# A change to a kernel

A Trainium2 kernel in raw Bass. Each change is traced through the code before it is run; then its result is given, and at the end why.

## The inputs

From the reference program:

~~~python
kernel_name = 'mk_recurrent_d1_jaxref_r4_60df3b'
~~~

The reference program's inputs, by name, type and shape:

~~~text
L0_attn_x: float32 [8, 512, 256]
L0_attn_w_q: float32 [256, 256]
L0_attn_w_k: float32 [256, 256]
L0_attn_w_v: float32 [256, 256]
L0_ffn_wqkv: float32 [2, 256, 1536]
L0_ffn_q_scale: float32 [2, 64]
L0_ffn_k_scale: float32 [2, 64]
L0_ffn_wo: float32 [2, 512, 256]
L0_ffn_ln_g: float32 [2, 256]
L0_ffn_ln_b: float32 [2, 256]
L0_ffn_w1: float32 [2, 256, 1364]
L0_ffn_b1: float32 [2, 1364]
L0_ffn_w2: float32 [2, 682, 256]
L0_ffn_b2: float32 [2, 256]
~~~

## The kernel

This version passes the check below. Parts that the changes do not touch are left out, as marked.

~~~python
from contextlib import ExitStack
import numpy as np
import concourse.bass as bass
from concourse import mybir
ALU = mybir.AluOpType
ACT = mybir.ActivationFunctionType
AX = mybir.AxisListType
F32 = mybir.dt.float32
F32R = mybir.dt.float32r
BF16 = mybir.dt.bfloat16
P = 128
B, N, D = 8, 512, 256
TT = N // P
KD = D // P
HEADS, DH = 8, 64
INNER = HEADS * DH
HID = int(D * 4 * 2 / 3)
# ... lines 18 to 25 left out
XW = 2 * (N + 4)
X1 = N + 4
NLE = "natural_log_exp_and_others"
def ge(engine, sem, value):
    if not isinstance(value, int) or value > 0:
        engine.wait_ge(sem, value)
def at(ap, i):
    return ap[:, bass.ds(i, 1)]
def x_view(xT, b):
    return xT[:, bass.ds(b, 1), 0:2 * X1].rearrange("p b (k c) -> p (b k) c", k=KD)[:, :, 0:N]
def h_view(xT, b):
    return xT[:, bass.ds(b, 1), 0:2 * (X1 - 1)].rearrange("p b (k c) -> p (b k) c", k=KD)[:, :, 0:N]
def spread(ap, n):
    return ap.unsqueeze(2).broadcast_to([ap.shape[0], ap.shape[1], n, ap.shape[2]])
def along(ap, n):
    return ap.unsqueeze(2).broadcast_to([ap.shape[0], ap.shape[1], n])
# ... lines 42 to 47 left out
class Weights:
    def __init__(self, ctx, nc, io):
        def sb(name, shape, dt=F32):
            return ctx.enter_context(nc.sbuf_tensor("w_" + name, shape, dt))
        self.io = io
        self.wq_hi = sb("wq_hi", [P, KD, 3 * INNER], F32R)
        self.wq_lo = sb("wq_lo", [P, KD, 3 * INNER], F32R)
        self.w1_hi = sb("w1_hi", [P, KD, W1T * P], F32R)
        self.w1_lo = sb("w1_lo", [P, KD, W1T * P], F32R)
        self.wo = sb("wo", [P, INNER // P, D])
        self.w2 = sb("w2", [P, HT, D])
# ... lines 59 to 67 left out
        self.S = {n: ctx.enter_context(nc.semaphore("w_" + n)) for n in names}
# ... lines 69 to 71 left out
    def load_w1(self, sp, layer, stage):
        w1 = self.io["w1"][layer].rearrange("(k p) n -> p k n", p=P)
        sp.wait_ge(self.S["w1pad"], layer + 1)
        for s in range(2):
            sp.dma_start(stage[:, :, s * HFULL * P:(s + 1) * HFULL * P], w1[:, :, s * HID:s * HID + HFULL * P]).then_inc(self.S["w1_in"], 16)
            c = 2 * HFULL * P + s * GATE0
            sp.dma_start(stage[:, :, c:c + HREM], w1[:, :, s * HID + HFULL * P:(s + 1) * HID]).then_inc(self.S["w1_in"], 16)
# ... lines 79 to 105 left out
    def high_wqkv(self, act, layer, stage, k):
        act.wait_ge(self.S[f"wq_in{k}"], 16 * (layer + 1))
        act.activation(self.wq_hi[:, k, :], stage[:, k, :], ACT.Copy).then_inc(self.S["wq_hi"], 1)
    def high_w1(self, act, layer, stage, k):
        act.wait_ge(self.S["w1_in"], 64 * (layer + 1))
        act.wait_ge(self.S["small"], self.SMALL)
        act.activation(self.w1_hi[:, k, :], stage[:, k, :], ACT.Copy, scale=self.gcol[:, layer, k:k + 1]).then_inc(self.S["w1_hi"], 1)
    def low_wqkv(self, dve, layer, stage, k):
        dve.wait_ge(self.S["wq_hi"], KD * layer + k + 1)
        dve.tensor_tensor(self.wq_lo[:, k, :], stage[:, k, :], self.wq_hi[:, k, :].bitcast(F32), ALU.subtract).then_inc(self.S["wq_lo"], 1)
    def low_w1(self, dve, layer, stage, k):
        dve.wait_ge(self.S["w1_hi"], KD * layer + k + 1)
        dve.scalar_tensor_tensor(out=self.w1_lo[:, k, :], in0=stage[:, k, :], scalar=self.gcol[:, layer, k:k + 1],
                                 in1=self.w1_hi[:, k, :].bitcast(F32), op0=ALU.mult, op1=ALU.subtract).then_inc(self.S["w1_lo"], 1)
# ... lines 120 to 129 left out
def attention_block(nc, io, W, xT, ident, identb, epsc):
    ctx = ExitStack()
    with ctx:
        def sb(name, shape, dt=F32):
            return ctx.enter_context(nc.sbuf_tensor(name, shape, dt))
        def pb(name):
            return ctx.enter_context(nc.psum_tensor(name, [P, 512], F32))
# ... lines 137 to 146 stand in the diff
        cosT, sinT, x_in = (tables[:, j * TT * D:(j + 1) * TT * D].rearrange("p (t d) -> p t d", t=TT) for j in range(3))
        stage1 = tables[:, 0:KD * W1T * P].rearrange("p (k n) -> p k n", k=KD)
        scl = sb("a_scl", [P, LAYERS, 2, DH])
        scls = sb("a_scls", [P, LAYERS, 2, DH])
        maskT = sb("a_mask", [P, N], BF16)
        stats = sb("a_stats", [P, TT, 6])
        mv = sb("a_mv", [P, TT, 2])
        spare = sb("a_spare", [P, 1])
        lnv = sb("a_lnv", [P, TT])
        rstd = sb("a_rstd", [P, TT])
        xn = sb("a_xn", [P, TT, D])
        hhi = sb("a_hhi", [P, KD, N], F32R)
        hlo = sb("a_hlo", [P, KD, N], F32R)
        raw = sb("a_raw", [P, 2, QKW])
        t2 = sb("a_t2", [P, 2, QKW])
        rot = sb("a_rot", [P, TT, QKW])
        V = sb("a_v", [P, TT, D])
        QK = sb("a_qk", [P, 2 * KD, N])
        Pr = sb("a_p", [P, TT, N])
        PT = sb("a_pt", [P, TT, N])
        mx = sb("a_mx", [P, TT])
        nb = sb("a_nb", [P, TT])
        sums = sb("a_sums", [P, TT])
        rinv = sb("a_rinv", [P, TT])
        O = sb("a_o", [P, TT, D])
        ring = [pb("a_ring0"), pb("a_ring1")]
        psT = pb("a_psT")
# ... lines 174 to 180 stand in the diff
        start_at_zero(nc, S.values())
        block = ctx.enter_context(nc.Block())
        x_v = io["x"].rearrange("b (t p) d -> b p t d", p=P)
        s_v = io["s"].rearrange("b (t p) d -> b p t d", p=P)
        scale = 1.0 / np.sqrt(D)
# ... lines 186 to 194 stand in the diff
            sp.dma_start(x_in[:, :, :], x_v[0]).then_inc(S["x_in0"], 16)
            for j, w in enumerate(("wq", "wk", "wv")):
                sp.dma_start(wraw[:, KD * j:KD * (j + 1), :], io[w].rearrange("(k p) d -> p k d", p=P)).then_inc(S["w_in"], 16)
            sp.dma_start(cosT[:, :, :], io["acos"]).then_inc(S["c_in"], 16)
            sp.dma_start(sinT[:, :, :], io["asin"]).then_inc(S["c_in"], 16)
            sp.dma_start(maskT[:, :], io["amask"]).then_inc(S["c_in"], 16)
            W.load_small(sp, scl, scls)
# ... lines 202 to 224 stand in the diff
            pool.wait_ge(S["c_in"], 48)
            pool.wait_ge(WS["small"], W.SMALL)
            for l in range(LAYERS):
                for tab, s in ((W.cosT, scl), (W.sinT, scls)):
                    rows = tab[:, l].rearrange("p t j d -> p t (j d)")
                    pool.tensor_tensor(rows, rows, s[:, l].rearrange("p j d -> p (j d)").unsqueeze(1).broadcast_to([P, TT, 2 * DH]), ALU.mult).then_inc(WS["tabs"], 1)
            def step(i, front, back):
                if front:
                    for t in range(TT):
                        ge(pool, S["proj_sb"], TILES * i + t + 1)
                        ge(pool, S["rot_done"], TT * i + t - 1)
                        src = raw[:, t % 2, :].rearrange("p (q c s) -> p q c s", q=2, s=2)
                        dst = t2[:, t % 2, :].rearrange("p (q c s) -> p q c s", q=2, s=2)
                        tab = sinT[:, t, :].rearrange("p (c s) -> p c s", s=2).unsqueeze(1).broadcast_to([P, 2, D // 2, 2])
                        pool.tensor_tensor(dst[:, :, :, 0], src[:, :, :, 1], tab[:, :, :, 0], ALU.mult).then_inc(S["t2_done"], 1)
                        pool.tensor_tensor(dst[:, :, :, 1], src[:, :, :, 0], tab[:, :, :, 1], ALU.mult).then_inc(S["t2_done"], 1)
            pipeline(pool, step)
# ... lines 242 to 252 stand in the diff
                if t < TT:
                    ge(act, S["rot_done"], TT * i + t - 1)
                    act.activation(raw[:, t % 2, :], ring[t % 2][:, :], ACT.Copy).then_inc(S["proj_sb"], 1)
                else:
                    act.activation(V[:, t - TT, :], ring[t % 2][:, 0:D], ACT.Copy).then_inc(S["proj_sb"], 1)
            def norm(i):
                ge(act, S["agg"], i + 1)
                act.activation(lnv[:, :], mv[:, :, 1], ACT.Ln, bias=epsc[:, 0:1]).then_inc(S["lnv"], 1)
                ge(act, S["lnv"], i + 1)
                act.activation(rstd[:, :], lnv[:, :], ACT.Exp, scale=-0.5).then_inc(S["rstd"], 1)
            def high(i):
# ... lines 264 to 269 stand in the diff
                act.activation(Pr[:, t, 0:w], psS[t % 2][:, 0:w], ACT.Exp, bias=nb[:, t:t + 1], scale=scale,
                               accum_out=sums[:, t:t + 1]).then_inc(S["exp_done"], 1)
            def out(i, t):
                ge(act, S["o_ps"], TT * (i - 1) + t + 1)
                ge(act, S["rinv_done"], TT * (i - 1) + t + 1)
# ... lines 275 to 288 stand in the diff
                if back:
                    softmax(i, 2)
                    out(i, 0)
                if not front:
                    W.high_wqkv(act, 0, stage_q, 1)
                if front:
                    proj(i, 1)
                if back:
                    softmax(i, 3)
                    out(i, 1)
                if front:
                    proj(i, 2)
                if back:
                    out(i, 2)
                if front:
                    proj(i, 3)
                if back:
                    out(i, 3)
                if not front:
# ... lines 308 to 325 stand in the diff
                ge(dve, S["x_in0"], 16 * (i + 1))
                for t in range(TT):
                    dve.bn_stats(stats[:, t, :], x_in[:, t, :]).then_inc(S["bn"], 1)
                ge(dve, S["bn"], TT * (i + 1))
                dve.memset(spare[:, :], 0.0)
                for t in range(TT):
                    last = dve.bn_aggr(mv[:, t, :], stats[:, t, :])
                last.then_inc(S["agg"], 1)
                ge(dve, S["rstd"], i + 1)
                for t in range(TT):
                    last = dve.tensor_scalar(xn[:, t, :], x_in[:, t, :], mv[:, t, 0:1], rstd[:, t:t + 1], ALU.subtract, ALU.mult)
                last.then_inc(S["xn"], 1)
            def low(i):
                ge(dve, S["xT_ps"], i + 1)
# ... lines 340 to 348 stand in the diff
                tab = cosT[:, t, :].unsqueeze(1).broadcast_to([P, 2, D])
                dve.tensor_tensor(r, raw[:, t % 2, :].rearrange("p (q d) -> p q d", q=2), tab, ALU.mult).then_inc(S["t1_done"], 1)
                ge(dve, S["t1_done"], TT * i + t + 1)
                ge(dve, S["t2_done"], 2 * (TT * i + t + 1))
                dve.tensor_tensor(rot[:, t, :], rot[:, t, :], t2[:, t % 2, :], ALU.add).then_inc(S["rot_done"], 1)
            def maxima(i, t):
# ... lines 355 to 360 left out
                ge(dve, S["exp_done"], TT * (i - 1) + t + 1)
                dve.reciprocal(rinv[:, t:t + 1], sums[:, t:t + 1]).then_inc(S["rinv_done"], 1)
            def p_copy(i, t):
                w = (t + 1) * P
                ge(dve, S["pT_ps"], TT * (i - 1) + t + 1)
# ... lines 366 to 372 stand in the diff
                    dve.wait_ge(S["t2_done"], 2 * TT * B)
                    dve.memset(stage1[:, :, 2 * HFULL * P:], 0.0).then_inc(WS["w1pad"], 1)
                if back:
# ... lines 376 to 384 stand in the diff
                    p_copy(i, 1)
                if front:
                    rotate(i, 0)
                if back:
                    inverse(i, 2)
                    maxima(i, 3)
                    p_copy(i, 2)
                if front:
                    rotate(i, 1)
                if back:
                    inverse(i, 3)
                    p_copy(i, 3)
                if not front:
                    for k in range(KD):
                        W.low_wqkv(dve, 0, stage_q, k)
                    for k in range(KD):
                        W.low_w1(dve, 0, stage1, k)
                    W.b1_columns(dve, 0, psT)
# ... lines 403 to 422 stand in the diff
                for k in range(KD):
                    for t in range(TT):
                        last = pe.transpose(ring[k][:, t * P:(t + 1) * P], xn[:, t, k * P:(k + 1) * P], ident[:, :])
                last.then_inc(S["xT_ps"], 1)
            def project(i, t):
                c0, w = (0, QKW) if t < TT else (QKW, D)
# ... lines 429 to 435 stand in the diff
                for k in range(KD):
                    for a, w_ in ((hhi, whi), (hhi, wlo), (hlo, whi)):
                        last = pe.matmul(ring[t % 2][:, 0:w], a[:, k, tok], w_[:, k, c0:c0 + w], start=(m == 0), stop=(m == 3 * KD - 1))
                        m += 1
# ... lines 440 to 448 stand in the diff
                ge(pe, S["qkT_sb"], TT * i)
                if t >= 2:
                    ge(pe, S["exp_done"], TT * (i - 1) + t - 1)
                pe.matmul(psS[t % 2][:, 0:w], identb[:, :], maskT[:, N - w:N], start=True, stop=False)
                for k in range(KD):
                    last = pe.matmul(psS[t % 2][:, 0:w], QK[:, k, t * P:(t + 1) * P], QK[:, KD + k, 0:w], start=False, stop=(k == KD - 1))
                last.then_inc(S["s_ps"], 1)
            def p_transposes(i, t):
# ... lines 457 to 459 left out
                for k in range(t + 1):
                    last = pe.transpose(psP[t % 2][:, k * P:(k + 1) * P], Pr[:, t, k * P:(k + 1) * P], ident[:, :])
                last.then_inc(S["pT_ps"], 1)
            def values(i, t):
                ge(pe, S["pT_sb"], TT * (i - 1) + t + 1)
                ge(pe, S["proj_sb"], TILES * i)
                if t:
                    ge(pe, S["o_sb"], TT * (i - 1) + t)
                for k in range(t + 1):
# ... lines 469 to 480 stand in the diff
                if back:
                    scores(i, 2)
                    p_transposes(i, 1)
                    values(i, 0)
                if front:
                    project(i, 1)
                if back:
                    scores(i, 3)
                    p_transposes(i, 2)
                    values(i, 1)
                if front:
                    project(i, 2)
                if back:
                    p_transposes(i, 3)
                    values(i, 2)
                if front:
                    project(i, 3)
                if back:
                    values(i, 3)
# ... lines 500 to 509 stand in the diff
    with ctx, stack:
        def sb(name, shape, dt=F32):
            return ctx.enter_context(nc.sbuf_tensor("l_" + name, shape, dt))
        def pb(name, n=1):
            return ctx.enter_context(nc.psum_tensor("l_" + name, [P, 512 * n], F32))
        def sem(name):
            return ctx.enter_context(nc.semaphore("l_" + name))
        QKW = 2 * INNER
        wq_hi, wq_lo, w1_hi, w1_lo, wo, w2 = W.wq_hi, W.wq_lo, W.w1_hi, W.w1_lo, W.wo, W.w2
        b1col, b2col = W.b1col, W.b2col
        cosT, sinT, maskT = W.cosT, W.sinT, W.maskT
        att = sb("att", [P, 2, B * TT * D])
        def part(half, quarter, quarters=1):
            return att[:, half, quarter * 2 * QKW:(quarter + quarters) * 2 * QKW]
        raw = part(0, 0).rearrange("p (a c) -> p a c", a=2)
        Pr = raw
        tmp = part(0, 1).rearrange("p (a c) -> p a c", a=2)
        sq, t2 = tmp[:, 0, :], tmp[:, 1, :]
        OT = tmp[:, :, :].rearrange("p a (b c) -> p (a b) c", c=N)
        rot = part(1, 0, 2).rearrange("p (a c) -> p a c", a=TT)
        PT = rot
# ... lines 531 to 535 left out
        hhi = sb("hhi", [P, KD, N], F32R)
        hlo = sb("hlo", [P, KD, N], F32R)
        ffn_buf = sb("ffn", [P, 6 + HT, N])
        FW = ffn_buf[:, 0:6, :]
        stage1 = FW[:, :, :].rearrange("p a b -> p (a b)")[:, 0:KD * W1T * P].rearrange("p (k n) -> p k n", k=KD)
        dF, sqF, G = FW[:, 0:2, :], FW[:, 2:4, :], FW[:, 4:6, :]
        fhi = sb("fhi", [P, KD, N], F32R)
        flo = sb("flo", [P, KD, N], F32R)
        rstdF = sb("rstdF", [P, N])
        U = ffn_buf[:, 6:6 + HT, :]
        QT = part(1, 2, 2).rearrange("p (a b c) -> p a b c", a=2, b=INNER // P)
        stage = QT[:, :, :, :].rearrange("p a b c -> p (a b c)")[:, 0:KD * 3 * INNER].rearrange("p (k n) -> p k n", k=KD)
        KT = part(0, 2).rearrange("p (b c) -> p b c", b=INNER // P)
        V = part(0, 3).rearrange("p (t c) -> p t c", t=TT)
# ... lines 550 to 553 left out
        ring = [pb("ring0"), pb("ring1")]
        psS = pb("psS", 2)
        psP = pb("psP", 2)
        psF = pb("psF", 2)
        scores_of = (psS, psF)
        down_of = (psP[:, 0:N], psS[:, 0:N])
        hidden_of = ((psF[:, 0:N], psF[:, N:2 * N]), (ring[0][:, :], ring[1][:, :]))
# ... lines 561 to 565 left out
        S = {n: sem(n) for n in names}
        start_at_zero(nc, S.values())
        WS = W.S
        xs = att[:, :, :].rearrange("p j (b t d) -> p j b t d", b=B, t=TT)
# ... lines 570 to 573 left out
        def pipeline(e, step):
            step(0, 0, None)
            with e.Fori(1, B) as i:
                step(i, 0, 0)
            step(B, 1, 0)
            with e.Fori(B + 1, 2 * B) as i:
                step(i, 1, 1)
            step(2 * B, None, 1)
        @block.sync
        def _(sp):
            sp.wait_ge(S["s_ps"], HEADS * B)
            W.load_wqkv(sp, 1, stage)
            sp.wait_ge(S["wo_ps"], B)
            W.load_wo(sp, 1)
            W.load_w1(sp, 1, stage1)
            sp.wait_ge(S["w2_ps"], KD * B)
            W.load_w2(sp, 1)
            sp.wait_ge(S["wo_ps"], LAYERS * B)
            for half in range(2):
                few = slice(half * B // 2, (half + 1) * B // 2)
# ... lines 594 to 596 left out
        def _(pool):
            def rotate(i, t, l):
                ge(pool, S["proj_sb"], 3 * (TT * i + t) + 2)
                ge(pool, S["rot_done"], TT * i + t)
                for j in range(2):
                    src = raw[:, t % 2, j * INNER:(j + 1) * INNER].rearrange("p (h s d) -> p h s d", h=HEADS, s=2)
                    dst = t2[:, j * INNER:(j + 1) * INNER].rearrange("p (h s d) -> p h s d", h=HEADS, s=2)
                    tab = sinT[:, l, t, j, :].rearrange("p (s d) -> p s d", s=2)
                    for s in range(2):
                        pool.tensor_tensor(dst[:, :, s, :], src[:, :, 1 - s, :],
                                           tab[:, s, :].unsqueeze(1).broadcast_to([P, HEADS, DH // 2]), ALU.mult).then_inc(S["t2_done"], 1)
            def scale_k(i, t):
# ... lines 609 to 611 left out
                kr = heads_of(rot[:, t, INNER:QKW], HEADS)
                pool.tensor_tensor(kr, kr, along(rn[:, t, HEADS:2 * HEADS], DH), ALU.mult).then_inc(S["k_scaled"], 1)
            def step(i, la, lf):
                attn, ffn = la is not None, lf is not None
                turn = attn and ffn and la != lf
                def normalize():
                    ge(pool, S["rstdF_done"], i)
                    pool.tensor_tensor(dF, dF, rstdF[:, :].unsqueeze(1).broadcast_to([P, KD, N]), ALU.mult).then_inc(S["hn_done"], 1)
                if ffn and la != lf:
                    normalize()
                    pool.wait_ge(S["hn_done"], i)
                if attn and la != lf:
                    ge(pool, WS["wq_lo"], KD * (la + 1))
                    pool.memset(QT[DH:P, 0, :, :], 0.0)
                    pool.memset(QT[0:DH, 1, :, :], 0.0).then_inc(S["zeroed"], 1)
                    pool.wait_ge(S["zeroed"], la + 1)
                if attn:
                    for t in range(2):
                        rotate(i, t, la)
                        scale_k(i, t)
                if ffn and la == lf:
                    normalize()
                if attn:
                    rotate(i, 2, la)
                    scale_k(i, 2)
                if ffn:
                    ge(pool, S["f_hi"], i)
                    pool.tensor_tensor(flo[:, :, :], dF, fhi[:, :, :].bitcast(F32), ALU.subtract).then_inc(S["f_lo"], 1)
                if attn:
                    rotate(i, 3, la)
                    scale_k(i, 3)
                    for h in range(HEADS):
                        ge(pool, S["rinv_done"], HEADS * i + h + 1)
                        pr = Pr[:, h % 2, :].rearrange("p (t c) -> p t c", t=TT)
                        pool.tensor_tensor(pr[:, 0, P:2 * P], pr[:, 0, P:2 * P], rinv[:, h % 2, 0:1].broadcast_to([P, P]), ALU.mult)
                        pool.tensor_tensor(pr[:, 1:TT, :], pr[:, 1:TT, :], along(rinv[:, h % 2, 1:TT], 2 * P), ALU.mult).then_inc(S["p_done"], 1)
            pipeline(pool, step)
        @block.scalar
        def _(act):
            act.preload_act_table_set(NLE)
            def copies(i, t):
                for c in range(3):
# ... lines 654 to 657 left out
                    dst = raw[:, t % 2, c * INNER:(c + 1) * INNER] if c < 2 else V[:, t, :]
                    act.activation(dst, ring[(t + c) % 2][:, :], ACT.Copy).then_inc(S["proj_sb"], 1)
# ... lines 660 to 667 left out
            def high(b, n):
                ge(act, S["proj_ps"], 3 * TT * (n - 1))
                act.activation(hhi[:, :, :], h_view(xT, b), ACT.Copy).then_inc(S["h_hi"], 1)
            def q_evac(i, t):
                ge(act, S["qT_ps"], TT * i + t + 1)
                for par in range(2):
                    rows = slice(par * DH, (par + 1) * DH)
                    last = act.activation(QT[rows, par, :, t * P:(t + 1) * P], psS[rows, 0:512].rearrange("p (a c) -> p a c", c=P), ACT.Copy)
# ... lines 676 to 687 left out
            def p_evac(i, h):
                ge(act, S["pT_ps"], HEADS * i + h + 1)
                act.activation(PT[:, h % 2, 0:512], psP[:, 0:512], ACT.Copy).then_inc(S["pT_sb0"], 1)
# ... lines 691 to 699 left out
            def step(i, la, lf):
# ... lines 701 to 705 left out
                def inverse_deviation():
                    ge(act, S["var_ps"], i)
                    act.activation(rstdF[:, :], psF[:, N:2 * N], ACT.Ln, bias=epsc[:, 0:1]).then_inc(S["lnF_done"], 1)
# ... lines 709 to 713 left out
                if turn:
                    act.wait_ge(S["proj_ps"], 3 * TT * B)
                    for k in range(KD):
                        W.high_wqkv(act, 1, stage, k)
# ... lines 718 to 728 left out
                if ffn:
                    ge(act, S["hn_done"], i)
                    act.activation(fhi[:, :, :], dF, ACT.Copy).then_inc(S["f_hi"], 1)
# ... lines 732 to 742 left out
                if attn:
                    act.preload_act_table_set(NLE)
                    high((i + 1) % B, i + 2)
                    for h in range(HEADS + 3):
# ... lines 747 to 750 left out
                        if turn and 4 <= h < 4 + KD:
                            act.wait_ge(S["w1_ps"], HT * B)
                            W.high_w1(act, 1, stage1, h - 4)
                        if h >= 3 and h % 2 == 0:
                            pair = (h - 3) // 2
                            ge(act, S["o_ps"], HEADS // 2 * i + pair + 1)
                            act.activation(OT[:, pair, :], ring[pair % 2][:, :], ACT.Copy).then_inc(S["o_sb"], 1)
            high(0, 1)
            pipeline(act, step)
        @block.vector
        def _(dve):
            dve.memset(U[:, HFULL, :], 0.0)
            def rotate(i, t, l):
# ... lines 764 to 768 left out
                for j in range(2):
                    last = dve.tensor_tensor(heads_of(rot[:, t, j * INNER:(j + 1) * INNER], HEADS),
                                             heads_of(raw[:, t % 2, j * INNER:(j + 1) * INNER], HEADS),
                                             cosT[:, l, t, j, :].unsqueeze(1).broadcast_to([P, HEADS, DH]), ALU.mult)
# ... lines 773 to 775 left out
                dve.tensor_tensor(rot[:, t, :], rot[:, t, :], t2, ALU.add).then_inc(S["rot_done"], 1)
# ... lines 777 to 786 left out
            def low(b, n):
                ge(dve, S["h_hi"], n)
                dve.tensor_tensor(hlo[:, :, :], h_view(xT, b), hhi[:, :, :].bitcast(F32), ALU.subtract).then_inc(S["h_lo"], 1)
            def add_ffn(i, c, l):
                ge(dve, S["w2_ps"], KD * (i - 1) + c + 1)
                xk = xT[:, bass.ds(i - 1 - B * l, 1), c * X1:c * X1 + N]
                dve.scalar_tensor_tensor(out=xk, in0=down_of[c].unsqueeze(1), scalar=b2col[:, l, c:c + 1], in1=xk,
# ... lines 794 to 797 left out
            def step(i, la, lf):
                attn, ffn = la is not None, lf is not None
                turn = attn and ffn and la != lf
                def less_mean():
                    ge(dve, S["mean_ps"], i)
                    for k in range(KD):
                        last = dve.tensor_tensor(dF[:, k], dF[:, k], psF[:, 0:N], ALU.subtract)
# ... lines 805 to 807 left out
                if turn:
                    for k in range(KD):
                        W.low_wqkv(dve, 1, stage, k)
# ... lines 811 to 831 left out
                if turn:
                    ge(dve, S["u_done"], HT * i)
                    dve.memset(stage1[:, :, 2 * HFULL * P:], 0.0).then_inc(WS["w1pad"], 1)
                if attn:
                    low((i + 1) % B, i + 2)
                if not attn:
                    add_ffn(i, 0, lf)
                else:
                    ge(dve, S["sc_done"], i + 1)
                    for h in range(HEADS + 2):
# ... lines 842 to 849 left out
                        if h >= 2:
                            ge(dve, S["pT_ps"], HEADS * i + h - 1)
                            dve.tensor_copy(PT[:, h % 2, 512:896], psP[:, 512:896]).then_inc(S["pT_sb1"], 1)
# ... lines 853 to 857 left out
                        if turn and 4 <= h < 4 + KD:
                            W.low_w1(dve, 1, stage1, h - 4)
                if ffn:
                    add_ffn(i, 1, lf)
                if attn:
                    ge(dve, S["wo_ps"], i + 1)
                    for k in range(KD):
                        xk = xT[:, bass.ds(i - B * la, 1), k * X1:k * X1 + N]
                        dve.tensor_tensor(xk, xk, psP[:, k * N:(k + 1) * N].unsqueeze(1), ALU.add).then_inc(S["x_attn"], 1)
                    if turn:
                        W.b1_columns(dve, 1, psF)
                    ge(dve, S["x_attn"], KD * (i + 1))
                    dve.tensor_scalar(dF, h_view(xT, i - B * la), 1.0, None, ALU.mult).then_inc(S["h_ready"], 1)
            low(0, 1)
            pipeline(dve, step)
        @block.tensor
        def _(pe):
            def project(i, t):
                for c in range(3):
                    n = 3 * (TT * i + t) + c
                    if t == 0 and c == 0:
                        ge(pe, S["h_lo"], i + 1)
                    elif t or c > 1:
                        ge(pe, S["proj_sb"], n - 1)
                    m = 0
                    for k in range(KD):
                        for a, w in ((hhi, wq_hi), (hhi, wq_lo), (hlo, wq_hi)):
                            last = pe.matmul(ring[(t + c) % 2][:, :], a[:, k, t * P:(t + 1) * P], w[:, k, c * INNER:(c + 1) * INNER],
                                             start=(m == 0), stop=(m == 3 * KD - 1))
                            m += 1
                    last.then_inc(S["proj_ps"], 1)
            def mean(i):
                ge(pe, S["h_ready"], i)
                for k in range(KD):
                    last = pe.matmul(psF[:, 0:N], ones[:, :], dF[:, k], start=(k == 0), stop=(k == KD - 1))
                last.then_inc(S["mean_ps"], 1)
            def variance(i):
                ge(pe, S["sqF_done"], i)
                for k in range(KD):
                    last = pe.matmul(psF[:, N:2 * N], ones[:, :], sqF[:, k, :], start=(k == 0), stop=(k == KD - 1))
# ... lines 898 to 920 left out
            def transposes(i, t):
                n = TT * i + t
                for j, (there, free, done) in enumerate((("rot_done", "qT_sb", "qT_ps"), ("k_scaled", "kT_sb", "kT_ps"))):
# ... lines 924 to 926 left out
                    for a in range(INNER // P):
                        last = pe.transpose(psS[:, j * 512 + a * P:j * 512 + (a + 1) * P],
                                            rot[:, t, j * INNER + a * P:j * INNER + (a + 1) * P], ident[:, :])
# ... lines 930 to 942 left out
            def p_transposes(i, h, ffn):
# ... lines 944 to 949 left out
                for t in range(TT):
                    last = pe.transpose(psP[:, t * 2 * P:t * 2 * P + P], Pr[:, h % 2, t * 2 * P + P:(t + 1) * 2 * P], ident[:, :])
                    if t:
                        last = pe.transpose(psP[:, (t - 1) * 2 * P + P:t * 2 * P], Pr[:, h % 2, t * 2 * P:t * 2 * P + P], ident[:, :])
                last.then_inc(S["pT_ps"], 1)
            def values(i, h):
                pair, rows = h // 2, slice(h % 2 * DH, (h % 2 + 1) * DH)
# ... lines 957 to 962 left out
                for t in range(TT):
                    w = 2 * P if t < TT - 1 else P
                    last = pe.matmul(ring[pair % 2][rows, t * P:t * P + w], V[:, t, h * DH:(h + 1) * DH], PT[:, h % 2, t * 2 * P:t * 2 * P + w],
# ... lines 966 to 968 left out
            def output(i):
                for a in range(INNER // P):
                    ge(pe, S["o_sb"], HEADS // 2 * i + a + 1)
                    for c in range(KD):
                        last = pe.matmul(psP[:, c * N:(c + 1) * N], wo[:, a, c * P:(c + 1) * P], OT[:, a, :],
                                         start=(a == 0), stop=(a == INNER // P - 1))
                last.then_inc(S["wo_ps"], 1)
            def step(i, la, lf):
# ... lines 977 to 983 left out
                if attn:
                    project(i, 0)
                if ffn and la == lf:
                    mean(i)
                if attn:
                    project(i, 1)
# ... lines 990 to 992 left out
                if attn:
                    project(i, 2)
                    transposes(i, 1)
                    project(i, 3)
# ... lines 997 to 1011 left out
                if attn:
# ... lines 1013 to 1027 left out
                    if turn:
                        ge(pe, S["exp_done"], HEADS * (i + 1))
                        W.b1_products(pe, 1, stage1, psF)
# ... lines 1031 to 1038 left out
            pipeline(pe, step)
        stack.close()
        combine_block(nc, io, xT, ident, xs, xs_in, ffn_buf, (psS, psP))
def combine_block(nc, io, xT, ident, xs, xs_in, buffers, banks):
    ctx = ExitStack()
    with ctx:
# ... lines 1045 to 1050 left out
        S = {n: ctx.enter_context(nc.semaphore("c_" + n)) for n in names}
# ... lines 1052 to 1054 left out
        def pairs(e, body):
            for par in range(2):
                body(0, par)
            with e.Fori(1, B // 2) as i:
# ... lines 1059 to 1061 left out
        def _(sp):
            def store(i, par):
                b = 2 * i + par
                ge(sp, S["sum"], b + 1)
                sp.dma_start(o_v[bass.ds(b, 1)].rearrange("b p t d -> p b t d"), x_in[:, bass.ds(b, 1)]).then_inc(S["out"], 16)
            pairs(sp, store)
            sp.wait_ge(S["out"], 16 * B)
        @block.gpsimd
        def _(pool):
            for half in range(2):
                pool.wait_ge(xs_in[half], 32)
            def body(i, par):
# ... lines 1074 to 1076 left out
                pool.tensor_tensor(Q[:, par].unsqueeze(1), E[:, par].unsqueeze(1), s_in[:, bass.ds(b, 1)], ALU.mult).then_inc(S["prod"], 1)
# ... lines 1078 to 1087 left out
        def _(dve):
            def copy(i, par):
                b = 2 * i + par
                ge(dve, S["tr"], b - 1)
                dve.tensor_scalar(yT[:, par], x_view(xT, b), 1.0, None, ALU.mult).then_inc(S["yT"], 1)
            def add_x(i, par):
                b = 2 * i + par
                ge(dve, S["prod"], b + 1)
                xb = x_in[:, bass.ds(b, 1)]
                dve.tensor_tensor(xb, Q[:, par].unsqueeze(1), xb, ALU.add).then_inc(S["sum"], 1)
# ... lines 1098 to 1101 left out
            with dve.Fori(1, B // 2) as i:
# ... lines 1103 to 1105 left out
            for par in range(2):
                add_x(B // 2 - 1, par)
        @block.tensor
        def _(pe):
            def body(i, par):
# ... lines 1111 to 1113 left out
                for t in range(TT):
                    for k in range(KD):
                        last = pe.transpose(ps[par][:, t, k * P:(k + 1) * P], yT[:, par, k, t * P:(t + 1) * P], ident[:, :])
                last.then_inc(S["tr"], 1)
            pairs(pe, body)
def build(nc, io):
    with ExitStack() as ctx:
        xT = ctx.enter_context(nc.sbuf_tensor("xT", [P, B, XW], F32))
        ident = ctx.enter_context(nc.sbuf_tensor("ident", [P, P], F32))
# ... lines 1123 to 1127 left out
        with nc.Block() as block:
            @block.sync
            def _(sp):
                sp.dma_start(ident[:, :], io["ident"]).then_inc(id_in, 16)
                sp.wait_ge(id_in, 16)
            @block.vector
            def _(dve):
                dve.memset(ones[:, :], 1.0 / D)
                dve.memset(epsc[:, :], EPS)
                dve.memset(xT[:, :, X1 - 1], 0.0)
                dve.wait_ge(id_in, 16)
                dve.tensor_copy(identb[:, :], ident[:, :]).then_inc(id_bf, 1)
                dve.wait_ge(id_bf, 1)
        W = Weights(ctx, nc, io)
        attention_block(nc, io, W, xT, ident, identb, epsc)
        layers_block(nc, io, W, xT, ident, identb, ones, epsc)
# ... lines 1144 to 1175 left out
def kernel(**inputs):
# ... lines 1177 to 1185 left out
    for key, a in arrays.items():
        io[key[3:]] = nc.dram_tensor(key, a.shape, mybir.dt.from_np(a.dtype), kind="ExternalInput").ap()
    io["s"] = nc.dram_tensor("scratch_s", (B, N, D), F32, kind="Internal").ap()
    io["out"] = nc.dram_tensor("out_dram", (B, N, D), F32, kind="ExternalOutput").ap()
# ... lines 1190 to 1192 left out
~~~

## The check

Each version is built for the chip and then run in the instruction-level simulator with its race detector on. The run must end, and the outputs must be finite and agree with the reference within bounds. A version can fail by a data race, a semaphore race, a deadlock, NaN or inf, wrong values, a read of memory that it has not written, or a refusal by the build. The simulator fills memory that was never written with NaN and refuses most reads of bytes that still belong to an earlier tile.

## Change 1, to the kernel above

~~~diff
--- before.py
+++ after.py
@@ -137,10 +137,8 @@
         def sem(name):
             return ctx.enter_context(nc.semaphore("a_" + name))
         QKW = 2 * D
-        wboth = sb("aw_stage", [P, 2 * KD * 3 * D])
-        wst = wboth[:, 0:KD * 3 * D].rearrange("p (k n) -> p k n", k=KD)
-        wraw = wboth[:, KD * 3 * D:].rearrange("p (k n) -> p k n", k=3 * KD)
-        stage_q = wboth[:, 0:KD * 3 * INNER].rearrange("p (k n) -> p k n", k=KD)
+        stage_q = sb("aw_stage", [P, KD, 3 * INNER])
+        wraw = stage_q[:, 0, :].rearrange("p (k n) -> p k n", k=3 * KD)
         whi = sb("aw_hi", [P, KD, 3 * D], F32R)
         wlo = sb("aw_lo", [P, KD, 3 * D], F32R)
         tables = sb("a_tables", [P, 3 * TT * D])
@@ -174,7 +172,9 @@
         psS = [pb("a_psS0"), pb("a_psS1")]
         psP = [pb("a_psP0"), pb("a_psP1")]
         psO = pb("a_psO")
-        names = ("w_in c_in w_tr w_ev w_hi w_lo x_in0 bn agg lnv rstd xn xT_ps xT_hi xT_sb xT_lo "
+        w_bank = (ring[0], ring[1], psT)
+        qkT_bank = (psT, psP[0])
+        names = ("w_in c_in w_tr w_hi w_lo x_in0 bn agg lnv rstd xn xT_ps xT_hi xT_sb xT_lo "
                  "proj_ps proj_sb t2_done t1_done rot_done qkT_ps qkT_sb s_ps m_red m_bias exp_done "
                  "rinv_done pT_ps pT_sb o_ps o_sb out_dma").split()
         S = {n: sem(n) for n in names}
@@ -186,9 +186,12 @@
         TILES = 2 * TT
         def pipeline(e, step):
             step(0, True, False)
-            with e.Fori(1, B) as i:
+            with e.Fori(1, B - 1) as i:
                 step(i, True, True)
+            step(B - 1, True, True)
             step(B, False, True)
+        def has_next(i, front):
+            return front and not (isinstance(i, int) and i == B - 1)
         WS = W.S
         @block.sync
         def _(sp):
@@ -202,23 +205,18 @@
             W.load_wo(sp, 0)
             sp.wait_ge(WS["w2pad"], 1)
             W.load_w2(sp, 0)
-            sp.wait_ge(S["w_hi"], 1)
-            sp.wait_ge(S["w_lo"], 1)
             sp.wait_ge(S["w_tr"], 3)
             W.load_wqkv(sp, 0, stage_q)
             def step(i, front, back):
-                if front and not (isinstance(i, int) and i == B - 1):
+                if has_next(i, front):
                     ge(sp, S["xn"], i + 1)
                     sp.dma_start(at(x_in[:, :, :].unsqueeze(1), 0), x_v[bass.ds(i + 1, 1)].rearrange("b p t d -> p b t d")).then_inc(S["x_in0"], 16)
                 if back:
                     ge(sp, S["o_sb"], TT * i)
                     sp.dma_start(s_v[bass.ds(i - 1, 1)].rearrange("b p t d -> p b t d"), O[:, :, :].unsqueeze(1)).then_inc(S["out_dma"], 16)
-            step(0, True, False)
-            with sp.Fori(1, B - 1) as i:
-                step(i, True, True)
-            step(B - 1, False, True)
-            W.load_w1(sp, 0, stage1)
-            step(B, False, True)
+                if isinstance(i, int) and i == B - 1:
+                    W.load_w1(sp, 0, stage1)
+            pipeline(sp, step)
             sp.wait_ge(S["out_dma"], 16 * (B + 1))
         @block.gpsimd
         def _(pool):
@@ -242,11 +240,6 @@
         @block.scalar
         def _(act):
             act.preload_act_table_set(NLE)
-            for j in range(3 * KD // 2):
-                act.wait_ge(S["w_tr"], j + 1)
-                act.activation(wst[:, 0:KD, j * D:(j + 1) * D], ring[j % 2][:, :].rearrange("p (k o) -> p k o", k=KD), ACT.Copy).then_inc(S["w_ev"], 1)
-            act.wait_ge(S["w_ev"], 3)
-            act.activation(whi[:, :, :], wst[:, :, :], ACT.Copy).then_inc(S["w_hi"], 1)
             def proj(i, t):
                 n = TILES * i + t
                 ge(act, S["proj_ps"], n + 1)
@@ -264,6 +257,7 @@
                 ge(act, S["xT_ps"], i + 1)
                 for k in range(KD):
                     act.activation(hhi[:, k, :], ring[k][:, :], ACT.Copy).then_inc(S["xT_hi"], 1)
+                act.activation(xT[:, bass.ds(i, 1), X1:X1 + N], ring[1][:, :].unsqueeze(1), ACT.Copy).then_inc(S["xT_sb"], 1)
             def softmax(i, t):
                 w = (t + 1) * P
                 ge(act, S["m_bias"], TT * (i - 1) + t + 1)
@@ -275,14 +269,16 @@
                 if t == 0:
                     ge(act, S["out_dma"], 16 * i)
                 act.activation(O[:, t, :], psO[:, 0:D], ACT.Copy, scale=rinv[:, t:t + 1]).then_inc(S["o_sb"], 1)
+            def qk_evac(i, t):
+                ge(act, S["qkT_ps"], TT * i + t + 1)
+                act.activation(QK[:, :, t * P:(t + 1) * P], qkT_bank[t % 2][:, :].rearrange("p (a c) -> p a c", c=P), ACT.Copy).then_inc(S["qkT_sb"], 1)
             def step(i, front, back):
                 if front:
-                    norm(i)
+                    high(i)
                 if back:
                     softmax(i, 0)
                     softmax(i, 1)
                 if front:
-                    high(i)
                     proj(i, 0)
                 if not front:
                     W.high_wqkv(act, 0, stage_q, 0)
@@ -308,18 +304,25 @@
                     for k in range(KD):
                         W.high_w1(act, 0, stage1, k)
                 if front:
-                    for t in range(TT):
-                        ge(act, S["qkT_ps"], TT * i + t + 1)
-                        act.activation(QK[:, :, t * P:(t + 1) * P], psT[:, :].rearrange("p (a c) -> p a c", c=P), ACT.Copy).then_inc(S["qkT_sb"], 1)
-                    for t in range(TT, 2 * TT):
-                        proj(i, t)
+                    qk_evac(i, 0)
+                    qk_evac(i, 1)
+                    proj(i, TT)
+                    qk_evac(i, 2)
+                    proj(i, TT + 1)
+                    if has_next(i, front):
+                        norm(i + 1)
+                    qk_evac(i, 3)
+                    proj(i, TT + 2)
+                    proj(i, TT + 3)
+            norm(0)
+            for j in range(3):
+                act.wait_ge(S["w_tr"], j + 1)
+                act.activation(whi[:, :, j * D:(j + 1) * D], w_bank[j][:, :].rearrange("p (k o) -> p k o", k=KD), ACT.Copy).then_inc(S["w_hi"], 1)
             pipeline(act, step)
         @block.vector
         def _(dve):
             dve.memset(W.b1raw[:, :, :], 0.0).then_inc(WS["b1pad"], 1)
             dve.memset(W.w2[:, HFULL, :], 0.0).then_inc(WS["w2pad"], 1)
-            dve.wait_ge(S["w_hi"], 1)
-            dve.tensor_tensor(wlo[:, :, :], wst[:, :, :], whi[:, :, :].bitcast(F32), ALU.subtract).then_inc(S["w_lo"], 1)
             dve.memset(spare[:, :], 0.0).then_inc(S["out_dma"], 16)
             dve.wait_ge(S["c_in"], 48)
             def norm(i):
@@ -340,9 +343,7 @@
                 ge(dve, S["xT_hi"], KD * (i + 1))
                 for k in range(KD):
                     dve.tensor_tensor(hlo[:, k, :], ring[k][:, :], hhi[:, k, :].bitcast(F32), ALU.subtract).then_inc(S["xT_lo"], 1)
-                for k in range(KD):
-                    last = dve.tensor_copy(xT[:, bass.ds(i, 1), k * X1:k * X1 + N], ring[k][:, :].unsqueeze(1))
-                last.then_inc(S["xT_sb"], 1)
+                dve.tensor_copy(xT[:, bass.ds(i, 1), 0:N], ring[0][:, :].unsqueeze(1)).then_inc(S["xT_sb"], 1)
             def rotate(i, t):
                 ge(dve, S["proj_sb"], TILES * i + t + 1)
                 r = rot[:, t, :].rearrange("p (q d) -> p q d", q=2)
@@ -366,7 +367,7 @@
                 dve.tensor_copy(PT[:, t, 0:w], psP[t % 2][:, 0:w]).then_inc(S["pT_sb"], 1)
             def step(i, front, back):
                 if front:
-                    norm(i)
+                    low(i)
                 else:
                     dve.wait_ge(S["rot_done"], TT * B)
                     dve.wait_ge(S["xn"], B)
@@ -376,9 +377,6 @@
                     maxima(i, 0)
                     maxima(i, 1)
                     inverse(i, 0)
-                if front:
-                    low(i)
-                if back:
                     p_copy(i, 0)
                     inverse(i, 1)
                     maxima(i, 2)
@@ -403,20 +401,24 @@
                 if front:
                     rotate(i, 2)
                     rotate(i, 3)
+                    if has_next(i, front):
+                        norm(i + 1)
+            norm(0)
+            for j in range(3):
+                dve.wait_ge(S["w_hi"], j + 1)
+                part = slice(j * D, (j + 1) * D)
+                dve.tensor_tensor(wlo[:, :, part], w_bank[j][:, :].rearrange("p (k o) -> p k o", k=KD), whi[:, :, part].bitcast(F32), ALU.subtract).then_inc(S["w_lo"], 1)
             pipeline(dve, step)
         @block.tensor
         def _(pe):
             pe.wait_ge(S["w_in"], 48)
             for j in range(3):
-                if j >= 2:
-                    pe.wait_ge(S["w_ev"], j - 1)
                 for k in range(KD):
                     for o in range(KD):
-                        last = pe.transpose(ring[j % 2][:, k * D + o * P:k * D + (o + 1) * P],
+                        last = pe.transpose(w_bank[j][:, k * D + o * P:k * D + (o + 1) * P],
                                             wraw[:, KD * j + o, k * P:(k + 1) * P], ident[:, :])
                 last.then_inc(S["w_tr"], 1)
-            pe.wait_ge(S["w_ev"], 3)
-            pe.wait_ge(S["w_lo"], 1)
+            pe.wait_ge(S["w_lo"], 3)
             def x_transposes(i):
                 ge(pe, S["xn"], i + 1)
                 ge(pe, S["proj_sb"], TILES * i)
@@ -429,7 +431,7 @@
                 tok = slice((t % TT) * P, (t % TT + 1) * P)
                 if t < 2:
                     ge(pe, S["xT_lo"], KD * (i + 1))
-                    ge(pe, S["xT_sb"], i + 1)
+                    ge(pe, S["xT_sb"], KD * (i + 1))
                 else:
                     ge(pe, S["proj_sb"], TILES * i + t - 1)
                 m = 0
@@ -440,9 +442,10 @@
                 last.then_inc(S["proj_ps"], 1)
             def qk_transposes(i, t):
                 ge(pe, S["rot_done"], TT * i + t + 1)
-                ge(pe, S["qkT_sb"], TT * i + t)
+                if t >= 2:
+                    ge(pe, S["qkT_sb"], TT * i + t - 1)
                 for a in range(2 * KD):
-                    last = pe.transpose(psT[:, a * P:(a + 1) * P], rot[:, t, a * P:(a + 1) * P], ident[:, :])
+                    last = pe.transpose(qkT_bank[t % 2][:, a * P:(a + 1) * P], rot[:, t, a * P:(a + 1) * P], ident[:, :])
                 last.then_inc(S["qkT_ps"], 1)
             def scores(i, t):
                 w = (t + 1) * P
@@ -469,12 +472,11 @@
                     last = pe.matmul(psO[:, 0:D], PT[:, t, k * P:(k + 1) * P], V[:, k, :], start=(k == 0), stop=(k == t))
                 last.then_inc(S["o_ps"], 1)
             def step(i, front, back):
+                if front:
+                    x_transposes(i)
                 if back:
                     scores(i, 0)
                     scores(i, 1)
-                if front:
-                    x_transposes(i)
-                if back:
                     p_transposes(i, 0)
                 if front:
                     project(i, 0)
@@ -500,10 +502,14 @@
                 if not front:
                     W.b1_products(pe, 0, stage1, psT)
                 if front:
-                    for t in range(TT):
-                        qk_transposes(i, t)
-                    for t in range(TT, 2 * TT):
-                        project(i, t)
+                    qk_transposes(i, 0)
+                    qk_transposes(i, 1)
+                    project(i, TT)
+                    qk_transposes(i, 2)
+                    project(i, TT + 1)
+                    qk_transposes(i, 3)
+                    project(i, TT + 2)
+                    project(i, TT + 3)
             pipeline(pe, step)
 def layers_block(nc, io, W, xT, ident, identb, ones, epsc):
     ctx, stack = ExitStack(), ExitStack()
~~~

### Trace

1. Hunks in order.
- `stage_q`/`wraw`: `wboth` and `wst` go. `stage_q` is [P, 2, 1536]; `wraw` is its first row as six 256-wide pieces.
- Names: `w_ev` goes; `w_bank` = ring0, ring1, psT; `qkT_bank` = psT, psP0.
- `pipeline`: the loop runs over 1..B-2 and step B-1 is peeled; `has_next` is new.
- sync: the `w_hi`/`w_lo` waits go; `load_w1` moves inside step B-1.
- scalar: the `wst` evacuation goes; `high` also copies ring1 into xT; `qk_evac` is new; `norm(i + 1)` runs early; the weight rounding reads PSUM.
- vector: `low` copies only ring0 into xT; `norm` runs early; `wlo` is built per j.
- tensor: three weight banks; `xT_sb` threshold becomes KD*(i+1); x transposes go first; qk transposes alternate banks and interleave with projections.

2. Staging sizes. Old `wboth`: 2*2*768 = 3072 floats. New `stage_q`: 2*1536 = 3072. `wraw` takes 1536 = 6*256. No growth. Who may overwrite `wraw`? `W.load_wqkv(sp, 0, stage_q)` stands after `sp.wait_ge(S["w_tr"], 3)`, and the transposes are the only readers of `wraw`. The removed sync waits protected `wst`, which no longer exists.

3. Weight split. PE writes ring0, ring1, psT for j = 0, 1, 2, each with `w_tr`. ACT waits `w_tr` >= j+1, reads bank j, writes its `whi` slice. DVE waits `w_hi` >= j+1, then reads the same bank and `whi`. On bank j the order is PE, ACT, DVE, so the engines never share one. `wlo` has one PSUM input and one SBUF input, which is legal. PE waits `w_lo` >= 3 before overwriting ring0; that count implies all ACT reads too. No printed use of `w_ev` remains.

4. Start-up deadlock? ACT `norm(0)` waits `agg` 1; DVE `norm(0)` needs `x_in0` 16 and `c_in` 48, both issued by sync before its `w_tr` wait. DVE then waits `rstd` 1, which ACT supplies before its weight loop. PE's weight transposes need only `w_in`. No cycle.

5. Early norm, middle trip i = 3. DVE ends step 3 with `norm(4)`, needing `x_in0` >= 80. Sync issued that load in step 3 after `xn` >= 4, and its preceding store needed `o_sb` >= 8, reached in step 2. Does `norm(4)` overwrite xn while PE still reads trip 3? `low(3)` has waited `xT_ps` >= 4, which follows the transposes. ACT `norm(4)` waits `agg` >= 5; this DVE work comes after its `rotate(3, 3)`, whose `proj_sb` 28 ACT produced earlier. For i = 7 `has_next` is False on sync, ACT and DVE alike; for 0 it is True. Counts match: eight norms, eight loads.

6. Interleaved tail, i = 3. PE: qk0, qk1, project 4, qk2 (`qkT_sb` >= 13), project 5 (`proj_sb` >= 28), qk3 (`qkT_sb` >= 14), project 6 (29), project 7 (30). ACT: evac0, evac1, proj4, evac2, proj5, norm, evac3, proj6, proj7. qk2 needs evac0 and qk3 needs evac1, both earlier on ACT. Project 6 needs proj4 and project 7 needs proj5. Each wait looks backward.

7. psP0 now has two uses. `p_transposes(i, 2)` fills it and `p_copy(i, 2)` reads it. `qk_transposes(i, 1)` waits `rot_done` >= TT*i+2, and `rotate(i, 1)` follows `p_copy(i, 2)` on DVE; PE's `values(i, 2)` also waits `pT_sb` for that copy. The next `p_transposes(i+1, 0)` follows `scores(i+1, 0)`, which waits `qkT_sb` >= TT*(i+1), so evac3 has left psP0. The same wait frees psT, also before `b1_products` in step B.

8. QK and V. `qk_evac(i, t)` overwrites QK after `qkT_ps`, and PE issued batch i-1's scores before those transposes; the TensorE page states that matmuls complete in program order. `proj(i, 4)` writes V after `proj_ps`, itself after PE's `values`.

9. x transposes moved to the front. They wait `proj_sb` >= 8*i, so ACT has emptied both rings for batch i-1. DVE read the rings only in `low(i-1)`, before `project(i-1, 0)`. Hhi and hlo are rewritten only after `xT_ps`, hence after the old projections.

10. `xT_sb` now has two incrementing engines. For i = 0 PE needs 2, which takes both. Could ACT's next increment stand in for DVE's? `high(1)` needs `xT_ps` 2, which PE reaches only after `project(0, 0)` passed the count of 2. The count is unambiguous.

11. Bank use inside `high` and `low`, i = 0. ACT issues:
- hhi[0] from ring0, `xT_hi` = 1;
- hhi[1] from ring1, `xT_hi` = 2;
- `act.activation(xT[:, bass.ds(i, 1), X1:X1 + N], ring[1][:, :].unsqueeze(1), ACT.Copy).then_inc(S["xT_sb"], 1)`.

DVE issues `ge(dve, S["xT_hi"], KD * (i + 1))`, so it starts at 2, then hlo[0] from ring0, hlo[1] from ring1, and xT from ring0. Is ACT's second read of ring1 ordered against DVE's hlo[1] read of ring1? The `xT_hi` count of 2 comes before ACT's third instruction. DVE waits for nothing else until `low` ends, and ACT's copy waits for nothing from DVE. Only PE waits `xT_sb`. Nothing orders the two.

12. Does a pair of reads matter? Bytes are not corrupted by ordering, since both only read. The Trainium skill's PSUM page, however, says that two engines on one bank and quadrant at once raise a collision, ScalarE read with VectorE read included, and that the readers get wrong data. Both operands span all 128 partitions of ring1. In the earlier code both xT copies were on DVE, so ACT had left the rings before DVE entered; this hazard is new.

13. How near in time? With the page's figures, ACT's 512-element PSUM copy costs about (172+512)/1.2 = 570 ns; DVE's hlo[0] at 1x about (120+512)/0.96 = 658 ns. Both start around `xT_hi` = 2. ACT would usually leave ring1 just before DVE enters, by timing alone. A detector that demands an order reports it; one that looks only at actual overlap, or only at pairs with a write, may not.

14. Remaining places. xT columns 0 and X1 match `x_view`. The ACT output [P, 1, 512] matches its unsqueezed input. Lines 457 to 459 (waits of `p_transposes`) are left out and the verdict does not rest on them.

15. Weighing. Sizes, counts, deadlock and values hold. One fault stands: the unordered ACT and DVE reads of ring1, met in the first `high(0)`/`low(0)` and repeated each batch. It is a PSUM bank conflict with no semaphore between its parties. The forecast is a race report, with real doubt because both accesses are reads and timing tends to separate them.

Verdict before the run: it fails with a data race (chance of passing: 45 in 100).

### Result

The version failed with a data race.

~~~text
PsumBankConflict: PSUM bank conflict (core 0): DVE READ(a_ring1) and the earlier Activation READ(a_ring1) both use PSUM bank 1, partitions 0-31, and nothing orders them: the earlier instruction is Activation instruction #8 and engine DVE is only synchronized with Activation instructions through #7.
Prior Instruction I-303 : ACT Activation out=[dt.float32@xT_set+516:[[8256, 128], [1, 512]]] in=[dt.float32@a_ring1_set:[[512, 128], [1, 512]], 0, 1, 0] func=ActivationFunctionType.Copy  update:S[a_xT_sb]++1
Current Instruction I-569 : DVE TensorTensor out=[dt.float32r@a_hlo_set+512:[[1024, 128], [1, 512]]] in=[dt.float32@a_ring1_set:[[512, 128], [1, 512]], dt.float32@a_hhi_set+512:[[1024, 128], [1, 512]]] op=AluOpType.subtract  update:S[a_xT_lo]++1
~~~

## Trying a fix

Step 11 found this fault: Activation #8, I-303, is the ring1 copy into xT, and DVE's I-569, hlo[1], is synchronized only through #7, the second `xT_hi`. The repair must put the copy before #7's increment; the existing wait then covers every ACT read of ring1.

~~~diff
--- before.py
+++ after.py
@@ -256,7 +256,7 @@
             def high(i):
                 ge(act, S["xT_ps"], i + 1)
+                act.activation(xT[:, bass.ds(i, 1), X1:X1 + N], ring[1][:, :].unsqueeze(1), ACT.Copy).then_inc(S["xT_sb"], 1)
                 for k in range(KD):
                     act.activation(hhi[:, k, :], ring[k][:, :], ACT.Copy).then_inc(S["xT_hi"], 1)
-                act.activation(xT[:, bass.ds(i, 1), X1:X1 + N], ring[1][:, :].unsqueeze(1), ACT.Copy).then_inc(S["xT_sb"], 1)
             def softmax(i, t):
                 w = (t + 1) * P
~~~

DVE enters `low(i)` only after `xT_hi` reaches KD * (i + 1). With the copy first, that count follows all three ACT reads of the rings, in ACT's queue order. No wait or count is added, so no deadlock arises; `xT_sb` still gets two increments per batch before PE writes the rings again. The remaining risk is a later conflict that the first report hid, in the early norm or the second use of psP0; the printed waits seem to cover both. Chance of passing: 85 in 100.

The patched version passed the check.

The run confirms that an order inside ACT's queue is enough; the patched version was not run on a chip. The patch cures the fault. It gives up the overlap of the `xT` copy with `hlo[0]`. "must put the copy before" is too strong: a DVE wait on `xT_sb` before `hlo[1]` would also do. "every ACT read of ring1" does not take in the later ones: `proj(i, 1)` reads it after `hlo[1]`, ordered through `xT_lo` and `proj_ps`.

## Why change 1 failed

The rule comes from the message, and the PSUM page supports it: two engines may not use one PSUM bank and quadrant with nothing ordering them, even when both only read. Before the change both `xT` copies were DVE's, so ACT had finished with the rings by then. The page measures such reads colliding, with error 1004 and wrong data. A chip is exposed whenever the two overlap; how often is not run.

The trace in hindsight. Step 11 decided it and holds, with the rule from step 12 that two reads also collide.

The result settles step 13's doubt: the checker demands an order for a pair of reads, so a gap in time does not excuse it. The patched version passed with the early norm and the second use of psP0 unchanged, in agreement with steps 5 and 7.

To carry over. When a PSUM read moves from one engine to another, check every other engine's read of that bank and quadrant as if it were a write. A semaphore raised by the mover's earlier reads does not cover a read added after them.
